# Finer interleaving of the Gram and MLP steps for the last batch tiles, with the last tile's first layer accumulated in the transpose banks

A Trainium2 kernel in raw Bass, reviewed for correctness before it was run.

## The reference

~~~python
import numpy as np
import jax
import jax.numpy as jnp
def _softmax(x, axis=-1):
    return jax.nn.softmax(x, axis=axis)
def _gelu(x):
    return jax.nn.gelu(x, approximate=True)
def _silu(x):
    return jax.nn.silu(x)
def _sigmoid(x):
    return jax.nn.sigmoid(x)
def _layernorm(x, axis=-1, eps=1e-05):
    m = jnp.mean(x, axis=axis, keepdims=True)
    v = jnp.var(x, axis=axis, keepdims=True)
    return (x - m) / jnp.sqrt(v + eps)
def _scatter_add(tgt, idx, src, axis=0):
    return tgt.at[idx].add(src)
def _segment_sum(src, seg, n):
    return jax.ops.segment_sum(src, seg, n)
kernel_name = 'mk_dlrm_tower_d1_rec_r8_3ec779'
def setup_inputs(seed: int=0):
    np.random.seed(seed)
    _w = jnp.asarray
    def _rec_inputs():
        import jax
        import jax.numpy as jnp
        _tk = jax.random.key(seed)
        dense_ctx = jax.random.normal(jax.random.fold_in(_tk, 190), (512, 16), jnp.float32)
        ids = jnp.stack([jax.random.randint(jax.random.fold_in(_tk, 200 + f), (512,), 0, v, jnp.int32) for f, v in enumerate([12500, 1250, 12500, 1000, 125000, 1250, 1000, 1000, 1000, 1000, 1250, 12500, 12500, 12500, 1250, 12500, 12500, 1250, 1000, 1000, 1250, 1250, 12500, 1250, 1250, 1000, 1000, 1250, 1250, 1000, 1000, 1250])], axis=1)
        tbl_0 = 0.05 * jax.random.normal(jax.random.fold_in(_tk, 500 + 0), (12500, 128), jnp.float32)
        tbl_1 = 0.05 * jax.random.normal(jax.random.fold_in(_tk, 500 + 1), (1250, 128), jnp.float32)
        tbl_2 = 0.05 * jax.random.normal(jax.random.fold_in(_tk, 500 + 2), (12500, 128), jnp.float32)
        tbl_3 = 0.05 * jax.random.normal(jax.random.fold_in(_tk, 500 + 3), (1000, 128), jnp.float32)
        tbl_4 = 0.05 * jax.random.normal(jax.random.fold_in(_tk, 500 + 4), (125000, 128), jnp.float32)
        tbl_5 = 0.05 * jax.random.normal(jax.random.fold_in(_tk, 500 + 5), (1250, 128), jnp.float32)
        tbl_6 = 0.05 * jax.random.normal(jax.random.fold_in(_tk, 500 + 6), (1000, 128), jnp.float32)
        tbl_7 = 0.05 * jax.random.normal(jax.random.fold_in(_tk, 500 + 7), (1000, 128), jnp.float32)
        tbl_8 = 0.05 * jax.random.normal(jax.random.fold_in(_tk, 500 + 8), (1000, 128), jnp.float32)
        tbl_9 = 0.05 * jax.random.normal(jax.random.fold_in(_tk, 500 + 9), (1000, 128), jnp.float32)
        tbl_10 = 0.05 * jax.random.normal(jax.random.fold_in(_tk, 500 + 10), (1250, 128), jnp.float32)
        tbl_11 = 0.05 * jax.random.normal(jax.random.fold_in(_tk, 500 + 11), (12500, 128), jnp.float32)
        tbl_12 = 0.05 * jax.random.normal(jax.random.fold_in(_tk, 500 + 12), (12500, 128), jnp.float32)
        tbl_13 = 0.05 * jax.random.normal(jax.random.fold_in(_tk, 500 + 13), (12500, 128), jnp.float32)
        tbl_14 = 0.05 * jax.random.normal(jax.random.fold_in(_tk, 500 + 14), (1250, 128), jnp.float32)
        tbl_15 = 0.05 * jax.random.normal(jax.random.fold_in(_tk, 500 + 15), (12500, 128), jnp.float32)
        tbl_16 = 0.05 * jax.random.normal(jax.random.fold_in(_tk, 500 + 16), (12500, 128), jnp.float32)
        tbl_17 = 0.05 * jax.random.normal(jax.random.fold_in(_tk, 500 + 17), (1250, 128), jnp.float32)
        tbl_18 = 0.05 * jax.random.normal(jax.random.fold_in(_tk, 500 + 18), (1000, 128), jnp.float32)
        tbl_19 = 0.05 * jax.random.normal(jax.random.fold_in(_tk, 500 + 19), (1000, 128), jnp.float32)
        tbl_20 = 0.05 * jax.random.normal(jax.random.fold_in(_tk, 500 + 20), (1250, 128), jnp.float32)
        tbl_21 = 0.05 * jax.random.normal(jax.random.fold_in(_tk, 500 + 21), (1250, 128), jnp.float32)
        tbl_22 = 0.05 * jax.random.normal(jax.random.fold_in(_tk, 500 + 22), (12500, 128), jnp.float32)
        tbl_23 = 0.05 * jax.random.normal(jax.random.fold_in(_tk, 500 + 23), (1250, 128), jnp.float32)
        tbl_24 = 0.05 * jax.random.normal(jax.random.fold_in(_tk, 500 + 24), (1250, 128), jnp.float32)
        tbl_25 = 0.05 * jax.random.normal(jax.random.fold_in(_tk, 500 + 25), (1000, 128), jnp.float32)
        tbl_26 = 0.05 * jax.random.normal(jax.random.fold_in(_tk, 500 + 26), (1000, 128), jnp.float32)
        tbl_27 = 0.05 * jax.random.normal(jax.random.fold_in(_tk, 500 + 27), (1250, 128), jnp.float32)
        tbl_28 = 0.05 * jax.random.normal(jax.random.fold_in(_tk, 500 + 28), (1250, 128), jnp.float32)
        tbl_29 = 0.05 * jax.random.normal(jax.random.fold_in(_tk, 500 + 29), (1000, 128), jnp.float32)
        tbl_30 = 0.05 * jax.random.normal(jax.random.fold_in(_tk, 500 + 30), (1000, 128), jnp.float32)
        tbl_31 = 0.05 * jax.random.normal(jax.random.fold_in(_tk, 500 + 31), (1250, 128), jnp.float32)
        _rk = jax.random.fold_in(_tk, 7)
        W_top1 = 0.0441942 * jax.random.normal(jax.random.fold_in(_tk, 801), (512, 512), jnp.float32)
        W_top2 = 0.0441942 * jax.random.normal(jax.random.fold_in(_tk, 802), (512, 256), jnp.float32)
        W_top3 = 0.0625 * jax.random.normal(jax.random.fold_in(_tk, 803), (256, 1), jnp.float32)
        b_top1 = jnp.zeros((512,), jnp.float32)
        b_top2 = jnp.zeros((256,), jnp.float32)
        return (dense_ctx, ids, tbl_0, tbl_1, tbl_2, tbl_3, tbl_4, tbl_5, tbl_6, tbl_7, tbl_8, tbl_9, tbl_10, tbl_11, tbl_12, tbl_13, tbl_14, tbl_15, tbl_16, tbl_17, tbl_18, tbl_19, tbl_20, tbl_21, tbl_22, tbl_23, tbl_24, tbl_25, tbl_26, tbl_27, tbl_28, tbl_29, tbl_30, tbl_31, W_top1, b_top1, W_top2, b_top2, W_top3)
    dense_ctx, ids, tbl_0, tbl_1, tbl_2, tbl_3, tbl_4, tbl_5, tbl_6, tbl_7, tbl_8, tbl_9, tbl_10, tbl_11, tbl_12, tbl_13, tbl_14, tbl_15, tbl_16, tbl_17, tbl_18, tbl_19, tbl_20, tbl_21, tbl_22, tbl_23, tbl_24, tbl_25, tbl_26, tbl_27, tbl_28, tbl_29, tbl_30, tbl_31, W_top1, b_top1, W_top2, b_top2, W_top3 = _rec_inputs()
    def _L0_rec_setup():
        import jax, jax.numpy as jnp
        import numpy as np
        B, F, D = (2048, 32, 128)
        key = jax.random.key(seed)
        inputs = jax.random.normal(key, (B, F, D), dtype=jnp.float32)
        return {'inputs': inputs}
    _L0_rec_all = _L0_rec_setup()
    _L0_rec_in = {k: v for k, v in _L0_rec_all.items() if k in ()}
    del _L0_rec_all
    return {'dense_ctx': dense_ctx, 'ids': ids, 'tbl_0': tbl_0, 'tbl_1': tbl_1, 'tbl_2': tbl_2, 'tbl_3': tbl_3, 'tbl_4': tbl_4, 'tbl_5': tbl_5, 'tbl_6': tbl_6, 'tbl_7': tbl_7, 'tbl_8': tbl_8, 'tbl_9': tbl_9, 'tbl_10': tbl_10, 'tbl_11': tbl_11, 'tbl_12': tbl_12, 'tbl_13': tbl_13, 'tbl_14': tbl_14, 'tbl_15': tbl_15, 'tbl_16': tbl_16, 'tbl_17': tbl_17, 'tbl_18': tbl_18, 'tbl_19': tbl_19, 'tbl_20': tbl_20, 'tbl_21': tbl_21, 'tbl_22': tbl_22, 'tbl_23': tbl_23, 'tbl_24': tbl_24, 'tbl_25': tbl_25, 'tbl_26': tbl_26, 'tbl_27': tbl_27, 'tbl_28': tbl_28, 'tbl_29': tbl_29, 'tbl_30': tbl_30, 'tbl_31': tbl_31, 'W_top1': W_top1, 'b_top1': b_top1, 'W_top2': W_top2, 'b_top2': b_top2, 'W_top3': W_top3}
def reference(dense_ctx, ids, tbl_0, tbl_1, tbl_2, tbl_3, tbl_4, tbl_5, tbl_6, tbl_7, tbl_8, tbl_9, tbl_10, tbl_11, tbl_12, tbl_13, tbl_14, tbl_15, tbl_16, tbl_17, tbl_18, tbl_19, tbl_20, tbl_21, tbl_22, tbl_23, tbl_24, tbl_25, tbl_26, tbl_27, tbl_28, tbl_29, tbl_30, tbl_31, W_top1, b_top1, W_top2, b_top2, W_top3):
    import jax
    import jax.numpy as jnp
    def _L0_rec_ref(inputs):
        import jax, jax.numpy as jnp
        import numpy as np
        B, F, D = (2048, 32, 128)
        dot_products = jnp.einsum('bfd,bgd->bfg', inputs, inputs)
        num_feas = inputs.shape[1]
        iu, ju = jnp.triu_indices(num_feas, k=1)
        return dot_products[:, iu, ju]
    e = jnp.stack([tbl_0[ids[:, 0]], tbl_1[ids[:, 1]], tbl_2[ids[:, 2]], tbl_3[ids[:, 3]], tbl_4[ids[:, 4]], tbl_5[ids[:, 5]], tbl_6[ids[:, 6]], tbl_7[ids[:, 7]], tbl_8[ids[:, 8]], tbl_9[ids[:, 9]], tbl_10[ids[:, 10]], tbl_11[ids[:, 11]], tbl_12[ids[:, 12]], tbl_13[ids[:, 13]], tbl_14[ids[:, 14]], tbl_15[ids[:, 15]], tbl_16[ids[:, 16]], tbl_17[ids[:, 17]], tbl_18[ids[:, 18]], tbl_19[ids[:, 19]], tbl_20[ids[:, 20]], tbl_21[ids[:, 21]], tbl_22[ids[:, 22]], tbl_23[ids[:, 23]], tbl_24[ids[:, 24]], tbl_25[ids[:, 25]], tbl_26[ids[:, 26]], tbl_27[ids[:, 27]], tbl_28[ids[:, 28]], tbl_29[ids[:, 29]], tbl_30[ids[:, 30]], tbl_31[ids[:, 31]]], axis=1)
    z = _L0_rec_ref(e)
    z = z.reshape(z.shape[0], -1)
    h = jnp.concatenate([z, dense_ctx], axis=1)
    h = jnp.maximum(h @ W_top1 + b_top1, 0.0)
    h = jnp.maximum(h @ W_top2 + b_top2, 0.0)
    y = h @ W_top3
    return y
_drawn_inputs = setup_inputs
def setup_inputs(seed=0):
    import zlib
    import numpy as np
    out = dict(_drawn_inputs(seed))
    spreads = {'b_top1': (0.0, 0.1), 'b_top2': (0.0, 0.1)}
    factors = {}
    for name, (base, spread) in spreads.items():
        noise = np.random.default_rng([zlib.crc32(name.encode()), seed]).standard_normal(out[name].shape)
        drawn = base * np.exp(spread * noise) if base else spread * noise
        out[name] = jnp.asarray(drawn.astype(out[name].dtype))
    for name, factor in factors.items():
        out[name] = (out[name] * factor).astype(out[name].dtype)
    return out
~~~

## The kernel before

This version passed the check below.

~~~python
import concourse.bass as bass
from concourse import mybir
from contextlib import ExitStack
BATCH = 512
DIM = 128
DENSE = 16
P = 128
TILES = BATCH // P
QUADRANTS = 4
HID1, HID2 = 512, 256
H1B, H2B = HID1 // P, HID2 // P
QUADS = P // QUADRANTS
GQ = 8
GROUNDS = QUADS // GQ
TGROUP = 4
HALF = 16
SELECT_ROWS = 1000
MOST_SELECTED = 11
def feature_runs(features):
    runs = []
    for f in features:
        if runs and runs[-1][-1] == f - 1 and len(runs[-1]) < TGROUP:
            runs[-1].append(f)
        else:
            runs.append([f])
    return runs
def pair_row(a, b):
    return a * (2 * NF - a - 1) // 2 + b - a - 1
NF = 2 * HALF
SLOTS = HALF // QUADRANTS
def w1_pieces():
    pieces = []
    for m in range(HALF):
        j, c = m // SLOTS, m % SLOTS
        pieces.append((32 * j + m + 1, 1, HALF - 1, c, 1, pair_row(m, m + 1)))
        if m < HALF - 1:
            pieces.append((32 * j + HALF + m + 1, 1, HALF - 1 - m, c, 1, pair_row(HALF + m, HALF + m + 1)))
        pieces.append((32 * j + m, 32, 1, c, SLOTS - c, pair_row(m, HALF + m)))
        if j < QUADRANTS - 1:
            pieces.append((32 * (j + 1) + m, 32, QUADRANTS - 1 - j, 0, SLOTS, pair_row(m, HALF + SLOTS * (j + 1))))
    return pieces
def dlrm_tower(nc, dense, ids, tables, w1, b1, w2, b2, w3, y):
    fp32 = mybir.dt.float32
    fp32r = mybir.dt.float32r
    i32 = mybir.dt.int32
    ACT = mybir.ActivationFunctionType
    ALU = mybir.AluOpType
    selected = [f for f in range(NF) if tables[f].shape[0] == SELECT_ROWS][:MOST_SELECTED]
    gathered = [f for f in range(NF) if f not in selected]
    S, G = len(selected), len(gathered)
    RP = 8
    RH = RP // 2
    TPART = SELECT_ROWS // RP
    assert TPART * RP == SELECT_ROWS and TPART <= P
    runs = feature_runs(gathered)
    NR = len(runs)
    OH = 4
    TB = 3
    pieces = w1_pieces()
    ctx = ExitStack()
    with ctx:
        def sb(name, shape, dt=fp32):
            return ctx.enter_context(nc.sbuf_tensor(name, shape, dt))
        def pb(name, shape):
            return ctx.enter_context(nc.psum_tensor(name, shape, fp32))
        def sem(name):
            return ctx.enter_context(nc.semaphore(name))
        idx = sb("idx", [P, TILES, NF], i32)
        idf = sb("idf", [P, TILES, NF])
        idr = sb("idr", [P, TILES, NF], fp32r)
        idT = sb("idT", [P, BATCH], fp32r)
        emb = sb("emb", [P, TILES, G, DIM])
        embT = sb("embT", [P, BATCH, NF])
        ident = sb("ident", [P, P])
        identr = sb("identr", [P, P], fp32r)
        zeros = sb("zeros", [P, 1])
        first_row = sb("first_row", [P, 1])
        gap = sb("gap", [P, HALF], i32)
        above = sb("above", [P, HALF], i32)
        mask = sb("mask", [P, HALF], i32)
        table = sb("table", [P, TB, RP, DIM])
        hi = sb("hi", [P, 2, RP, DIM], fp32r)
        lo = sb("lo", [P, 2, RP, DIM], fp32r)
        idb = sb("idb", [P, 2, BATCH])
        onehot = sb("onehot", [P, OH, BATCH], fp32r)
        den = sb("den", [P, TILES, DENSE])
        den32 = sb("den32", [DENSE, BATCH])
        w1den = sb("w1den", [DENSE, HID1])
        den_parts = sb("den_parts", [P, BATCH], fp32r)
        w1den_parts = sb("w1den_parts", [P, HID1], fp32r)
        w1s = sb("w1s", [P, SLOTS, HID1])
        w2s = sb("w2s", [P, H1B, HID2])
        w3s = sb("w3s", [P, H2B])
        b1s = sb("b1s", [P, H1B])
        b2s = sb("b2s", [P, H2B])
        zT = sb("zT", [P, 2, SLOTS, P])
        h1 = sb("h1", [P, 2, H1B, P])
        h2 = sb("h2", [P, 2, H2B, P])
        ys = sb("ys", [1, BATCH])
        tp = [pb(f"tp{i}", [P, TGROUP, P]) for i in range(2)]
        gram = [pb(f"gram{i}", [P, GQ, P]) for i in range(2)]
        mlp = [pb(f"mlp{i}", [P, 4, P]) for i in range(2)]
        def mlp_bank(t, half):
            return mlp[(t + half) % 2]
        sel_ps = [gram[0][:, 4 * i:4 * i + 4, :].rearrange("p a b -> p (a b)") for i in range(2)]
        idb_ps = [gram[1][:, 4 * i:4 * i + 4, :].rearrange("p a b -> p (a b)") for i in range(2)]
        idx_in = sem("idx_in")
        rows_in = [[sem(f"rows_in_{t}_{g}") for g in range(NR)] for t in range(TILES)]
        table_in = [[sem(f"table_in_{i}_{h}") for h in range(2)] for i in range(TB)]
        zeros_ready = sem("zeros_ready")
        ident_zero = sem("ident_zero")
        ident_ready = sem("ident_ready")
        first_ready = sem("first_ready")
        gap_ready = sem("gap_ready")
        above_ready = sem("above_ready")
        mask_ready = sem("mask_ready")
        identr_ready = sem("identr_ready")
        idf_ready = sem("idf_ready")
        idT_zero = sem("idT_zero")
        idT_full = sem("idT_full")
        idT_ready = sem("idT_ready")
        parts_zero = sem("parts_zero")
        denT_full = sem("denT_full")
        den32_ready = sem("den32_ready")
        den_hi_ready = sem("den_hi_ready")
        den_lo_ready = sem("den_lo_ready")
        w1den_in = sem("w1den_in")
        w1_zero_act = sem("w1_zero_act")
        w1_zero_dve = sem("w1_zero_dve")
        w1_in = sem("w1_in")
        w_in = sem("w_in")
        den_in = sem("den_in")
        hi_ready = sem("hi_ready")
        lo_ready = sem("lo_ready")
        idb_full = sem("idb_full")
        idb_ready = sem("idb_ready")
        onehot_ready = sem("onehot_ready")
        onehot_used = sem("onehot_used")
        sel_out = sem("sel_out")
        tp_full = sem("tp_full")
        tp_out = sem("tp_out")
        gram_full = sem("gram_full")
        gram_merged = sem("gram_merged")
        gram_dve_out = sem("gram_dve_out")
        gram_act_out = sem("gram_act_out")
        l1_full = sem("l1_full")
        l1_out = sem("l1_out")
        l2_full = sem("l2_full")
        l2_out = sem("l2_out")
        l3_full = sem("l3_full")
        l3_out = sem("l3_out")
        y_out = sem("y_out")
        block = ctx.enter_context(nc.Block())
        STEPS = [("gram", 0), ("gram", 1), ("layer1", 0), ("layer23", 0), ("gram", 2), ("layer1", 1), ("layer23", 1),
                 ("layer1", 2), ("gram", 3), ("layer23", 2), ("layer1", 3), ("layer23", 3)]
        def runs_before_rounds(t):
            return [0, 1] if t == 0 else []
        def runs_after_round(t, r):
            if t + 1 == TILES:
                return []
            return list(range(NR))[2 * r + 2:2 * r + 4] if t == 0 else [r]
        def runs_after_rounds(t):
            return list(range(GROUNDS, NR)) if 0 < t < TILES - 1 else []
        @block.sync
        def _(sp):
            def load_w1(piece):
                p, step, n, c, m, row = piece
                sp.dma_start(w1s[p:p + step * (n - 1) + 1:step, c:c + m, :],
                             w1[row:row + n * m, :].rearrange("(a k) n -> a k n", k=m)).then_inc(w1_in, 16)
            sp.dma_start(idx[:, :, :], ids.rearrange("(t p) f -> p t f", p=P)).then_inc(idx_in, 16)
            per_turn = 5
            for x in range(S):
                if x >= TB:
                    sp.wait_ge(hi_ready, 2 * (x - TB + 1))
                    sp.wait_ge(lo_ready, 2 * (x - TB + 1))
                src = tables[selected[x]].rearrange("(p c) d -> p c d", c=RP)
                for h in range(2):
                    sp.dma_start(table[0:TPART, x % TB, RH * h:RH * (h + 1), :], src[:, RH * h:RH * (h + 1), :]
                                 ).then_inc(table_in[x % TB][h], 16)
                if x == 0:
                    sp.dma_start(den[:, :, :], dense.rearrange("(t p) f -> p t f", p=P)).then_inc(den_in, 16)
                    row = pair_row(NF - 2, NF - 1) + 1
                    sp.dma_start(w1den[0:DENSE, :], w1[row:row + DENSE, :]).then_inc(w1den_in, 16)
                if x == TB:
                    sp.wait_ge(w1_zero_act, 1)
                    sp.wait_ge(w1_zero_dve, 1)
                if x >= TB:
                    for piece in pieces[per_turn * (x - TB):per_turn * (x - TB + 1)]:
                        load_w1(piece)
            for piece in pieces[per_turn * (S - TB):]:
                load_w1(piece)
            sp.dma_start(w2s[:, :, :], w2.rearrange("(k p) n -> p k n", p=P)).then_inc(w_in, 16)
            with nc.allow_non_contiguous_dma(reason="short vectors"):
                sp.dma_start(w3s[:, :], w3.rearrange("(k p) o -> p (k o)", p=P)).then_inc(w_in, 16)
                sp.dma_start(b1s[:, :], b1.rearrange("(k p) -> p k", p=P)).then_inc(w_in, 16)
                sp.dma_start(b2s[:, :], b2.rearrange("(k p) -> p k", p=P)).then_inc(w_in, 16)
            sp.wait_ge(l3_out, TILES)
            sp.dma_start(y.rearrange("b o -> o b"), ys[:, :]).then_inc(y_out, 16)
            sp.wait_ge(y_out, 16)
        @block.gpsimd
        def _(pool):
            pool.memset(zeros[:, :], 0.0).then_inc(zeros_ready, 1)
            pool.memset(ident[:, :], 0.0).then_inc(ident_zero, 1)
            pool.wait_ge(ident_zero, 1)
            pool.affine_select(out=ident[:, :], in_=ident[:, :], compare_op=ALU.not_equal, fill=1.0,
                               base=0, pattern=[[-1, P]], channel_multiplier=1).then_inc(ident_ready, 1)
            pool.iota(first_row[:, :], pattern=[[0, 1]], base=0, channel_multiplier=-RP,
                      allow_small_or_imprecise_dtypes=True).then_inc(first_ready, 1)
            pool.wait_ge(first_ready, 1)
            for s in range(QUADRANTS):
                if s >= 1:
                    pool.wait_ge(gap_ready, s)
                pool.iota(gap[32 * s:32 * s + 32, :], pattern=[[-1, HALF]], base=0,
                          channel_multiplier=1).then_inc(gap_ready, 1)
            pool.wait_ge(idx_in, 16)
            for t in range(TILES):
                for g in range(NR):
                    for f in runs[g]:
                        pool.indirect_dma_start(emb[:, t, gathered.index(f), :], None, tables[f][:, :],
                                                bass.IndirectOffsetOnAxis(idx[:, t, f:f + 1], 0)
                                                ).then_inc(rows_in[t][g], 16)
        def gram_copy(engine, copy, t, r, quadrants, done):
            src = gram[(t * GROUNDS + r) % 2]
            dst = zT[:, t % 2, :, :].rearrange("p c (q s) -> p s q c", s=QUADRANTS)
            for s in quadrants:
                for j in range(QUADRANTS):
                    c0 = NF * s + HALF + SLOTS * j
                    last = copy(dst[32 * j:32 * j + 32, s, GQ * r:GQ * (r + 1), :],
                                src[32 * s:32 * s + 32, :, c0:c0 + SLOTS])
            last.then_inc(done, 1)
        @block.vector
        def _(dve):
            nc.vector.memset(w1s[:, 0:2, :], 0.0).then_inc(w1_zero_dve, 1)
            nc.vector.memset(idT[:, :].bitcast(fp32), 0.0).then_inc(idT_zero, 1)
            nc.vector.memset(den_parts[:, :].bitcast(fp32), 0.0).then_inc(parts_zero, 1)
            dve.wait_ge(idx_in, 16)
            nc.vector.tensor_copy(idr[:, :, :], idx[:, :, :]).then_inc(idf_ready, 1)
            nc.vector.tensor_copy(idf[:, :, :], idx[:, :, :]).then_inc(idf_ready, 1)
            dve.wait_ge(ident_ready, 1)
            nc.vector.tensor_copy(identr[:, :], ident[:, :]).then_inc(identr_ready, 1)
            dve.wait_ge(gap_ready, QUADRANTS)
            nc.vector.tensor_scalar(above[:, :], gap[:, :], 1.0, None, ALU.is_ge).then_inc(above_ready, 1)
            dve.wait_ge(above_ready, 1)
            nc.vector.scalar_tensor_tensor(out=mask[:, :], in0=gap[:, :], scalar=float(HALF - 1), in1=above[:, :],
                                           op0=ALU.is_le, op1=ALU.mult).then_inc(mask_ready, 1)
            def split_lo(x, h):
                dve.wait_ge(hi_ready, 2 * x + h + 1)
                if x >= 2:
                    dve.wait_ge(onehot_used, RP * (x - 1))
                part = slice(RH * h, RH * (h + 1))
                nc.vector.tensor_tensor(lo[0:TPART, x % 2, part, :], table[0:TPART, x % TB, part, :],
                                        hi[0:TPART, x % 2, part, :].bitcast(fp32), ALU.subtract
                                        ).then_inc(lo_ready, 1)
            def make_onehot(x, c):
                k = x * RP + c
                if k >= OH:
                    dve.wait_ge(onehot_used, k - OH + 1)
                nc.vector.tensor_scalar(onehot[0:TPART, k % OH, :], idb[0:TPART, x % 2, :], float(c), None,
                                        ALU.is_equal).then_inc(onehot_ready, 1)
            def split_dense_lo():
                dve.wait_ge(den_hi_ready, 4)
                for q in (2, 3):
                    nc.vector.tensor_tensor(den_parts[32 * q:32 * q + DENSE, :], den32[:, :],
                                            den_parts[0:DENSE, :].bitcast(fp32), ALU.subtract
                                            ).then_inc(den_lo_ready, 1)
                for q in (1, 3):
                    nc.vector.tensor_tensor(w1den_parts[32 * q:32 * q + DENSE, :], w1den[:, :],
                                            w1den_parts[0:DENSE, :].bitcast(fp32), ALU.subtract
                                            ).then_inc(den_lo_ready, 1)
            for x in range(S):
                split_lo(x, 0)
                dve.wait_ge(idb_ready, x + 1)
                for c in range(RH):
                    make_onehot(x, c)
                split_lo(x, 1)
                for c in range(RH, RP):
                    make_onehot(x, c)
            dve.wait_ge(mask_ready, 1)
            def take_gram(t):
                for r in range(GROUNDS):
                    n = t * GROUNDS + r
                    dve.wait_ge(gram_full, n + 1)
                    blocks = gram[n % 2][:, :, :].rearrange("p q (s f) -> p (q s) f", s=QUADRANTS)
                    nc.vector.copy_predicated(blocks[:, :, HALF:NF],
                                              mask[:, :].unsqueeze(1).broadcast_to([P, GQ * QUADRANTS, HALF]),
                                              blocks[:, :, 0:HALF]).then_inc(gram_merged, 1)
                    dve.wait_ge(gram_merged, n + 1)
                    if t >= 2:
                        dve.wait_ge(l1_full, 2 * (t - 1))
                    gram_copy(dve, nc.vector.tensor_copy, t, r, (0, 1), gram_dve_out)
            def take_layer1(t):
                if t == 0:
                    dve.wait_ge(w_in, 64)
                for hb in range(H1B):
                    dve.wait_ge(l1_full, 2 * t + hb // 2 + 1)
                    nc.vector.tensor_scalar(h1[:, t % 2, hb, :], mlp_bank(t, hb // 2)[:, hb % 2, :],
                                            b1s[:, hb:hb + 1], 0.0, ALU.add, ALU.max).then_inc(l1_out, 1)
            def take_layer23(t):
                for ob in range(H2B):
                    dve.wait_ge(l2_full, H2B * t + ob + 1)
                    nc.vector.tensor_scalar(h2[:, t % 2, ob, :], mlp_bank(t, ob)[:, 2, :], b2s[:, ob:ob + 1], 0.0,
                                            ALU.add, ALU.max).then_inc(l2_out, 1)
                dve.wait_ge(l3_full, t + 1)
                nc.vector.tensor_copy(ys[0:1, t * P:(t + 1) * P], mlp_bank(t, 0)[0:1, 3, :]).then_inc(l3_out, 1)
            split_dense_lo()
            for step, t in STEPS:
                {"gram": take_gram, "layer1": take_layer1, "layer23": take_layer23}[step](t)
        def early_runs(x):
            return [x - 1] if 1 <= x <= NR else []
        @block.scalar
        def _(act):
            def tp_copy(t, g):
                act.wait_ge(tp_full, t * NR + g + 1)
                n, f = len(runs[g]), runs[g][0]
                nc.scalar.copy(embT[:, t * P:(t + 1) * P, f:f + n],
                               tp[g % 2][:, 0:n, :].rearrange("p f b -> p b f")).then_inc(tp_out, 1)
            def split_hi(x, h):
                act.wait_ge(table_in[x % TB][h], 16 * (x // TB + 1))
                if x >= 2:
                    act.wait_ge(onehot_used, RP * (x - 1))
                part = slice(RH * h, RH * (h + 1))
                nc.scalar.copy(hi[0:TPART, x % 2, part, :], table[0:TPART, x % TB, part, :]).then_inc(hi_ready, 1)
            def spread_ids(x):
                act.wait_ge(idb_full, x + 1)
                if x >= 2:
                    act.wait_ge(onehot_ready, RP * (x - 1))
                nc.scalar.activation(idb[:, x % 2, :], idb_ps[x % 2], ACT.Identity,
                                     bias=first_row[:, 0:1]).then_inc(idb_ready, 1)
            act.wait_ge(zeros_ready, 1)
            nc.scalar.activation(w1s[:, 2:SLOTS, :].rearrange("p c n -> p (c n)"),
                                 zeros[:, 0:1].broadcast_to([P, 2 * HID1]), ACT.Identity).then_inc(w1_zero_act, 1)
            nc.scalar.activation(w1den_parts[:, :], zeros[:, 0:1].broadcast_to([P, HID1]), ACT.Identity
                                 ).then_inc(parts_zero, 1)
            split_hi(0, 0)
            act.wait_ge(first_ready, 1)
            spread_ids(0)
            split_hi(0, 1)
            act.wait_ge(idT_zero, 1)
            act.wait_ge(idT_full, 1)
            nc.scalar.copy(idT[0:NF, :], mlp[0][0:NF, :, :].rearrange("p a b -> p (a b)")).then_inc(idT_ready, 1)
            for x in range(S):
                if x + 1 < S:
                    split_hi(x + 1, 0)
                    spread_ids(x + 1)
                    split_hi(x + 1, 1)
                for g in early_runs(x):
                    tp_copy(0, g)
                if x == 0:
                    act.wait_ge(denT_full, 1)
                    nc.scalar.copy(den32[:, :], mlp[1][0:DENSE, :, :].rearrange("p a b -> p (a b)")
                                   ).then_inc(den32_ready, 1)
                if 3 <= x < 5:
                    act.wait_ge(parts_zero, 2)
                    act.wait_ge(den32_ready, 1)
                    q = (0, 1)[x - 3]
                    nc.scalar.copy(den_parts[32 * q:32 * q + DENSE, :], den32[:, :]).then_inc(den_hi_ready, 1)
                if 5 <= x < 7:
                    act.wait_ge(w1den_in, 16)
                    q = (0, 2)[x - 5]
                    nc.scalar.copy(w1den_parts[32 * q:32 * q + DENSE, :], w1den[:, :]).then_inc(den_hi_ready, 1)
                act.wait_ge(onehot_used, RP * (x + 1))
                nc.scalar.copy(embT[:, :, selected[x]], sel_ps[x % 2]).then_inc(sel_out, 1)
            for g in range(S - 1, NR):
                tp_copy(0, g)
            for t in range(TILES):
                for g in runs_before_rounds(t):
                    tp_copy(t + 1, g)
                for r in range(GROUNDS):
                    act.wait_ge(gram_merged, t * GROUNDS + r + 1)
                    if t >= 2:
                        act.wait_ge(l1_full, 2 * (t - 1))
                    gram_copy(act, nc.scalar.copy, t, r, (2, 3), gram_act_out)
                    for g in runs_after_round(t, r):
                        tp_copy(t + 1, g)
                for g in runs_after_rounds(t):
                    tp_copy(t + 1, g)
        @block.tensor
        def _(pe):
            def transposes(t, g):
                pe.wait_ge(rows_in[t][g], 16 * len(runs[g]))
                k = t * NR + g
                if k >= 2:
                    pe.wait_ge(tp_out, k - 1)
                for i, f in enumerate(runs[g]):
                    last = nc.tensor.transpose(tp[g % 2][:, i, :], emb[:, t, gathered.index(f), :], ident[:, :])
                last.then_inc(tp_full, 1)
            def broadcast_ids(x):
                if x >= 2:
                    pe.wait_ge(idb_ready, x - 1)
                if x == 1:
                    pe.wait_ge(idT_ready, 1)
                f = selected[x]
                nc.tensor.matmul(idb_ps[x % 2], identr[:, f:f + 1].broadcast_to([P, P]), idT[:, :],
                                 start=True, stop=True).then_inc(idb_full, 1)
            def warm_up(n):
                nc.tensor.matmul(tp[0][:, 0:n, :], ident[:, :], ident[:, :].unsqueeze(1).broadcast_to([P, n, P]),
                                 start=True, stop=True)
            pe.wait_ge(ident_ready, 1)
            warm_up(4)
            pe.wait_ge(identr_ready, 1)
            pe.wait_ge(idf_ready, 2)
            for t in range(TILES):
                last = nc.tensor.matmul(idb_ps[0][:, t * P:(t + 1) * P],
                                        idr[:, t, selected[0]:selected[0] + 1].broadcast_to([P, P]), identr[:, :],
                                        start=True, stop=True)
            last.then_inc(idb_full, 1)
            for t in range(TILES):
                last = nc.tensor.transpose(mlp[0][0:NF, t, :], idf[:, t, :], ident[:, :])
            last.then_inc(idT_full, 1)
            warm_up(2)
            for x in range(S):
                if x >= 2:
                    pe.wait_ge(sel_out, x - 1)
                for c in range(RP):
                    k = x * RP + c
                    if c == 1 and x + 1 < S:
                        broadcast_ids(x + 1)
                    if c % RH == 0:
                        pe.wait_ge(hi_ready, 2 * x + c // RH + 1)
                        pe.wait_ge(lo_ready, 2 * x + c // RH + 1)
                    pe.wait_ge(onehot_ready, k + 1)
                    nc.tensor.matmul(sel_ps[x % 2], hi[0:TPART, x % 2, c, :], onehot[0:TPART, k % OH, :],
                                     start=(c == 0), stop=False)
                    nc.tensor.matmul(sel_ps[x % 2], lo[0:TPART, x % 2, c, :], onehot[0:TPART, k % OH, :],
                                     start=False, stop=(c == RP - 1)).then_inc(onehot_used, 1)
                if x == 0:
                    pe.wait_ge(den_in, 16)
                    for t in range(TILES):
                        last = nc.tensor.transpose(mlp[1][0:DENSE, t, :], den[:, t, :], ident[:, :])
                    last.then_inc(denT_full, 1)
                for g in early_runs(x):
                    transposes(0, g)
            for g in range(S - 1, NR):
                transposes(0, g)
            def gram_rounds(t):
                pe.wait_ge(tp_out, (t + 1) * NR)
                pe.wait_ge(sel_out, S)
                for r in range(GROUNDS):
                    n = t * GROUNDS + r
                    if n >= 2:
                        pe.wait_ge(gram_dve_out, n - 1)
                        pe.wait_ge(gram_act_out, n - 1)
                    for i in range(GQ):
                        b = t * P + QUADRANTS * (GQ * r + i)
                        quad = embT[:, b:b + QUADRANTS, :].rearrange("p s f -> p (s f)")
                        last = nc.tensor.matmul(gram[n % 2][:, i, :], quad, quad, start=True, stop=True)
                    last.then_inc(gram_full, 1)
                    for g in runs_after_round(t, r):
                        transposes(t + 1, g)
            def layer1(t):
                if t == 0:
                    pe.wait_ge(w1_in, 16 * len(pieces))
                    pe.wait_ge(w_in, 64)
                    pe.wait_ge(den_lo_ready, 4)
                    pe.wait_ge(den32_ready, 1)
                if t >= 1:
                    pe.wait_ge(l2_out, H2B * t)
                pe.wait_ge(gram_dve_out, (t + 1) * GROUNDS)
                pe.wait_ge(gram_act_out, (t + 1) * GROUNDS)
                for hb in range(H1B):
                    out, cols = mlp_bank(t, hb // 2)[:, hb % 2, :], slice(hb * P, (hb + 1) * P)
                    if hb == 2 and t >= 1:
                        pe.wait_ge(l3_out, t)
                    nc.tensor.matmul(out, w1den_parts[:, cols], den_parts[:, t * P:(t + 1) * P],
                                     start=True, stop=False)
                    for c in range(SLOTS):
                        last = nc.tensor.matmul(out, w1s[:, c, cols], zT[:, t % 2, c, :],
                                                start=False, stop=(c == SLOTS - 1))
                    if hb % 2:
                        last.then_inc(l1_full, 1)
                        fill("layer1", t, hb // 2)
            def layer23(t):
                for ob in range(H2B):
                    for hb in range(H1B):
                        if ob == 0:
                            pe.wait_ge(l1_out, H1B * t + max(hb + 1, 2))
                        last = nc.tensor.matmul(mlp_bank(t, ob)[:, 2, :], w2s[:, hb, ob * P:(ob + 1) * P], h1[:, t % 2, hb, :],
                                                start=(hb == 0), stop=(hb == H1B - 1))
                    last.then_inc(l2_full, 1)
                fill("layer23", t, 0)
                for ob in range(H2B):
                    pe.wait_ge(l2_out, H2B * t + ob + 1)
                    last = nc.tensor.matmul(mlp_bank(t, 0)[0:1, 3, :], w3s[:, ob:ob + 1], h2[:, t % 2, ob, :],
                                            start=(ob == 0), stop=(ob == H2B - 1))
                last.then_inc(l3_full, 1)
            FILLS = {("layer1", 0): (0, 2), ("layer23", 0): (2,),
                     ("layer1", 1): (0, 2), ("layer23", 1): (1,), ("layer1", 2): (1, 0)}
            todo = []
            def fill(step, t, point):
                for _ in range(FILLS.get((step, t), (0, 0))[point]):
                    tile, g = todo.pop(0)
                    transposes(tile, g)
            for step, t in STEPS:
                if step == "gram":
                    assert not todo
                    for g in runs_before_rounds(t):
                        transposes(t + 1, g)
                    gram_rounds(t)
                    todo += [(t + 1, g) for g in runs_after_rounds(t)]
                elif step == "layer1":
                    layer1(t)
                else:
                    layer23(t)
_INS = (['dense_ctx', 'ids'] + [f'tbl_{f}' for f in range(32)]
        + ['W_top1', 'b_top1', 'W_top2', 'b_top2', 'W_top3'])
def kernel(**inputs):
    import numpy as _np
    import concourse.bacc as _bacc
    from concourse import mybir as _mybir
    from concourse.bass_utils import run_bass_kernel_spmd as _run
    nc = _bacc.Bacc("TRN2", target_bir_lowering=False, num_devices=1)
    arrays, args = {}, {}
    for name in _INS:
        a = _np.ascontiguousarray(inputs[name])
        arrays[f"in_{name}"] = a
        args[name] = nc.dram_tensor(f"in_{name}", a.shape, _mybir.dt.from_np(a.dtype), kind="ExternalInput").ap()
    y = nc.dram_tensor("out_y", (BATCH, 1), _mybir.dt.float32, kind="ExternalOutput").ap()
    dlrm_tower(nc, args['dense_ctx'], args['ids'], [args[f'tbl_{f}'] for f in range(32)],
               args['W_top1'], args['b_top1'], args['W_top2'], args['b_top2'], args['W_top3'], y)
    r = _run(nc, [arrays], core_ids=[0])
    return r.results[0]["out_y"]
~~~

## The change

The change breaks the Gram and MLP schedule into single Gram rounds, layer-1 halves, layer 2 and layer 3, so that the tail of the kernel can be interleaved more closely. Tile 2's second layer-1 half now sits between Gram rounds of tile 3. Tile 3's first layer starts before tile 2's third layer, because its outputs go to the two `tp` banks, which no transpose needs any more. The last tile's layer 2 runs both output blocks over the first two hidden blocks before the last two, so that it can begin while the second half is still being evacuated.

~~~diff
--- before.py
+++ after.py
@@ -101,8 +101,11 @@
         gram = [pb(f"gram{i}", [P, GQ, P]) for i in range(2)]
         mlp = [pb(f"mlp{i}", [P, 4, P]) for i in range(2)]
         def mlp_bank(t, half):
             return mlp[(t + half) % 2]
+        def l1_block(t, hb):
+            bank = mlp_bank(t, hb // 2) if t + 1 < TILES else tp[hb // 2]
+            return bank[:, hb % 2, :]
         sel_ps = [gram[0][:, 4 * i:4 * i + 4, :].rearrange("p a b -> p (a b)") for i in range(2)]
         idb_ps = [gram[1][:, 4 * i:4 * i + 4, :].rearrange("p a b -> p (a b)") for i in range(2)]
         idx_in = sem("idx_in")
         rows_in = [[sem(f"rows_in_{t}_{g}") for g in range(NR)] for t in range(TILES)]
@@ -150,10 +153,15 @@
         l3_full = sem("l3_full")
         l3_out = sem("l3_out")
         y_out = sem("y_out")
         block = ctx.enter_context(nc.Block())
-        STEPS = [("gram", 0), ("gram", 1), ("layer1", 0), ("layer23", 0), ("gram", 2), ("layer1", 1), ("layer23", 1),
-                 ("layer1", 2), ("gram", 3), ("layer23", 2), ("layer1", 3), ("layer23", 3)]
+        STEPS = ([("gram", 0, r) for r in range(GROUNDS)] + [("gram", 1, r) for r in range(GROUNDS)]
+                 + [("layer1", 0, 0), ("layer1", 0, 1), ("layer2", 0, None), ("layer3", 0, None)]
+                 + [("gram", 2, r) for r in range(GROUNDS)]
+                 + [("layer1", 1, 0), ("layer1", 1, 1), ("layer2", 1, None), ("layer3", 1, None), ("layer1", 2, 0)]
+                 + [("gram", 3, 0), ("gram", 3, 1), ("layer1", 2, 1), ("gram", 3, 2), ("gram", 3, 3)]
+                 + [("layer2", 2, None), ("layer1", 3, 0), ("layer3", 2, None), ("layer1", 3, 1)]
+                 + [("layer2", 3, None), ("layer3", 3, None)])
         def runs_before_rounds(t):
             return [0, 1] if t == 0 else []
         def runs_after_round(t, r):
             if t + 1 == TILES:
@@ -275,37 +283,38 @@
                 split_lo(x, 1)
                 for c in range(RH, RP):
                     make_onehot(x, c)
             dve.wait_ge(mask_ready, 1)
-            def take_gram(t):
-                for r in range(GROUNDS):
-                    n = t * GROUNDS + r
-                    dve.wait_ge(gram_full, n + 1)
-                    blocks = gram[n % 2][:, :, :].rearrange("p q (s f) -> p (q s) f", s=QUADRANTS)
-                    nc.vector.copy_predicated(blocks[:, :, HALF:NF],
-                                              mask[:, :].unsqueeze(1).broadcast_to([P, GQ * QUADRANTS, HALF]),
-                                              blocks[:, :, 0:HALF]).then_inc(gram_merged, 1)
-                    dve.wait_ge(gram_merged, n + 1)
-                    if t >= 2:
-                        dve.wait_ge(l1_full, 2 * (t - 1))
-                    gram_copy(dve, nc.vector.tensor_copy, t, r, (0, 1), gram_dve_out)
-            def take_layer1(t):
-                if t == 0:
+            def take_gram(t, r):
+                n = t * GROUNDS + r
+                dve.wait_ge(gram_full, n + 1)
+                blocks = gram[n % 2][:, :, :].rearrange("p q (s f) -> p (q s) f", s=QUADRANTS)
+                nc.vector.copy_predicated(blocks[:, :, HALF:NF],
+                                          mask[:, :].unsqueeze(1).broadcast_to([P, GQ * QUADRANTS, HALF]),
+                                          blocks[:, :, 0:HALF]).then_inc(gram_merged, 1)
+                dve.wait_ge(gram_merged, n + 1)
+                if t >= 2:
+                    dve.wait_ge(l1_full, 2 * (t - 1))
+                gram_copy(dve, nc.vector.tensor_copy, t, r, (0, 1), gram_dve_out)
+            def take_layer1(t, half):
+                if t == 0 and half == 0:
                     dve.wait_ge(w_in, 64)
-                for hb in range(H1B):
-                    dve.wait_ge(l1_full, 2 * t + hb // 2 + 1)
-                    nc.vector.tensor_scalar(h1[:, t % 2, hb, :], mlp_bank(t, hb // 2)[:, hb % 2, :],
+                dve.wait_ge(l1_full, 2 * t + half + 1)
+                for hb in (2 * half, 2 * half + 1):
+                    nc.vector.tensor_scalar(h1[:, t % 2, hb, :], l1_block(t, hb),
                                             b1s[:, hb:hb + 1], 0.0, ALU.add, ALU.max).then_inc(l1_out, 1)
-            def take_layer23(t):
+            def take_layer2(t, _):
                 for ob in range(H2B):
                     dve.wait_ge(l2_full, H2B * t + ob + 1)
                     nc.vector.tensor_scalar(h2[:, t % 2, ob, :], mlp_bank(t, ob)[:, 2, :], b2s[:, ob:ob + 1], 0.0,
                                             ALU.add, ALU.max).then_inc(l2_out, 1)
+            def take_layer3(t, _):
                 dve.wait_ge(l3_full, t + 1)
                 nc.vector.tensor_copy(ys[0:1, t * P:(t + 1) * P], mlp_bank(t, 0)[0:1, 3, :]).then_inc(l3_out, 1)
             split_dense_lo()
-            for step, t in STEPS:
-                {"gram": take_gram, "layer1": take_layer1, "layer23": take_layer23}[step](t)
+            take = {"gram": take_gram, "layer1": take_layer1, "layer2": take_layer2, "layer3": take_layer3}
+            for step, t, part in STEPS:
+                take[step](t, part)
         def early_runs(x):
             return [x - 1] if 1 <= x <= NR else []
         @block.scalar
         def _(act):
@@ -431,77 +440,80 @@
                 for g in early_runs(x):
                     transposes(0, g)
             for g in range(S - 1, NR):
                 transposes(0, g)
-            def gram_rounds(t):
-                pe.wait_ge(tp_out, (t + 1) * NR)
-                pe.wait_ge(sel_out, S)
-                for r in range(GROUNDS):
-                    n = t * GROUNDS + r
-                    if n >= 2:
-                        pe.wait_ge(gram_dve_out, n - 1)
-                        pe.wait_ge(gram_act_out, n - 1)
-                    for i in range(GQ):
-                        b = t * P + QUADRANTS * (GQ * r + i)
-                        quad = embT[:, b:b + QUADRANTS, :].rearrange("p s f -> p (s f)")
-                        last = nc.tensor.matmul(gram[n % 2][:, i, :], quad, quad, start=True, stop=True)
-                    last.then_inc(gram_full, 1)
-                    for g in runs_after_round(t, r):
+            def gram_round(t, r):
+                if r == 0:
+                    assert not todo
+                    for g in runs_before_rounds(t):
                         transposes(t + 1, g)
-            def layer1(t):
-                if t == 0:
+                    pe.wait_ge(tp_out, (t + 1) * NR)
+                    pe.wait_ge(sel_out, S)
+                n = t * GROUNDS + r
+                if n >= 2:
+                    pe.wait_ge(gram_dve_out, n - 1)
+                    pe.wait_ge(gram_act_out, n - 1)
+                for i in range(GQ):
+                    b = t * P + QUADRANTS * (GQ * r + i)
+                    quad = embT[:, b:b + QUADRANTS, :].rearrange("p s f -> p (s f)")
+                    last = nc.tensor.matmul(gram[n % 2][:, i, :], quad, quad, start=True, stop=True)
+                last.then_inc(gram_full, 1)
+                for g in runs_after_round(t, r):
+                    transposes(t + 1, g)
+                if r == GROUNDS - 1:
+                    todo.extend((t + 1, g) for g in runs_after_rounds(t))
+            def layer1(t, half):
+                if t == 0 and half == 0:
                     pe.wait_ge(w1_in, 16 * len(pieces))
                     pe.wait_ge(w_in, 64)
                     pe.wait_ge(den_lo_ready, 4)
                     pe.wait_ge(den32_ready, 1)
-                if t >= 1:
-                    pe.wait_ge(l2_out, H2B * t)
-                pe.wait_ge(gram_dve_out, (t + 1) * GROUNDS)
-                pe.wait_ge(gram_act_out, (t + 1) * GROUNDS)
-                for hb in range(H1B):
-                    out, cols = mlp_bank(t, hb // 2)[:, hb % 2, :], slice(hb * P, (hb + 1) * P)
-                    if hb == 2 and t >= 1:
-                        pe.wait_ge(l3_out, t)
+                if half == 0:
+                    if 1 <= t < TILES - 1:
+                        pe.wait_ge(l2_out, H2B * t)
+                    if t == TILES - 1:
+                        pe.wait_ge(tp_out, TILES * NR)
+                    pe.wait_ge(gram_dve_out, (t + 1) * GROUNDS)
+                    pe.wait_ge(gram_act_out, (t + 1) * GROUNDS)
+                elif 1 <= t < TILES - 1:
+                    pe.wait_ge(l3_out, t)
+                for hb in (2 * half, 2 * half + 1):
+                    out, cols = l1_block(t, hb), slice(hb * P, (hb + 1) * P)
                     nc.tensor.matmul(out, w1den_parts[:, cols], den_parts[:, t * P:(t + 1) * P],
                                      start=True, stop=False)
                     for c in range(SLOTS):
                         last = nc.tensor.matmul(out, w1s[:, c, cols], zT[:, t % 2, c, :],
                                                 start=False, stop=(c == SLOTS - 1))
-                    if hb % 2:
-                        last.then_inc(l1_full, 1)
-                        fill("layer1", t, hb // 2)
-            def layer23(t):
-                for ob in range(H2B):
-                    for hb in range(H1B):
-                        if ob == 0:
-                            pe.wait_ge(l1_out, H1B * t + max(hb + 1, 2))
-                        last = nc.tensor.matmul(mlp_bank(t, ob)[:, 2, :], w2s[:, hb, ob * P:(ob + 1) * P], h1[:, t % 2, hb, :],
-                                                start=(hb == 0), stop=(hb == H1B - 1))
-                    last.then_inc(l2_full, 1)
-                fill("layer23", t, 0)
+                last.then_inc(l1_full, 1)
+            def layer2(t, _):
+                order = [(ob, hb) for ob in range(H2B) for hb in range(H1B)]
+                if t == TILES - 1:
+                    order.sort(key=lambda block: block[1] // 2)
+                    pe.wait_ge(l2_out, H2B * t)
+                    pe.wait_ge(l3_out, t)
+                for i, (ob, hb) in enumerate(order):
+                    if t < TILES - 1 and i < H1B:
+                        pe.wait_ge(l1_out, H1B * t + max(hb + 1, 2))
+                    elif t == TILES - 1 and ob == 0:
+                        pe.wait_ge(l1_out, H1B * t + hb + 1)
+                    last = nc.tensor.matmul(mlp_bank(t, ob)[:, 2, :], w2s[:, hb, ob * P:(ob + 1) * P],
+                                            h1[:, t % 2, hb, :], start=(hb == 0), stop=(hb == H1B - 1))
+                    if hb == H1B - 1:
+                        last.then_inc(l2_full, 1)
+            def layer3(t, _):
                 for ob in range(H2B):
                     pe.wait_ge(l2_out, H2B * t + ob + 1)
                     last = nc.tensor.matmul(mlp_bank(t, 0)[0:1, 3, :], w3s[:, ob:ob + 1], h2[:, t % 2, ob, :],
                                             start=(ob == 0), stop=(ob == H2B - 1))
                 last.then_inc(l3_full, 1)
-            FILLS = {("layer1", 0): (0, 2), ("layer23", 0): (2,),
-                     ("layer1", 1): (0, 2), ("layer23", 1): (1,), ("layer1", 2): (1, 0)}
+            FILLS = {("layer1", 0, 1): 2, ("layer2", 0, None): 2,
+                     ("layer1", 1, 1): 2, ("layer2", 1, None): 1, ("layer1", 2, 0): 1}
             todo = []
-            def fill(step, t, point):
-                for _ in range(FILLS.get((step, t), (0, 0))[point]):
-                    tile, g = todo.pop(0)
-                    transposes(tile, g)
-            for step, t in STEPS:
-                if step == "gram":
-                    assert not todo
-                    for g in runs_before_rounds(t):
-                        transposes(t + 1, g)
-                    gram_rounds(t)
-                    todo += [(t + 1, g) for g in runs_after_rounds(t)]
-                elif step == "layer1":
-                    layer1(t)
-                else:
-                    layer23(t)
+            do = {"gram": gram_round, "layer1": layer1, "layer2": layer2, "layer3": layer3}
+            for step, t, part in STEPS:
+                do[step](t, part)
+                for _ in range(FILLS.get((step, t, part), 0)):
+                    transposes(*todo.pop(0))
 _INS = (['dense_ctx', 'ids'] + [f'tbl_{f}' for f in range(32)]
         + ['W_top1', 'b_top1', 'W_top2', 'b_top2', 'W_top3'])
 def kernel(**inputs):
     import numpy as _np
~~~

## The check

The check is the build for the chip, then a run in the instruction-level simulator with its race detector on. The run must end, and the outputs must be finite and agree with the reference within bounds. The ways it can end:

A. it passes
B. a data race: two accesses to the same memory (SBUF, PSUM or DRAM) that nothing orders, a PSUM bank conflict among them
C. a semaphore race: a wait that different increments can meet, or an increment or clear that is not ordered with a wait and can change what the wait sees
D. deadlock or hang: instructions wait on each other for ever, whether the build finds the cycle, the simulator stops, or the run times out
E. NaN or inf turns up in an output or on the way
F. wrong values: finite, but they differ from the reference by more than the check allows
G. a read of memory that was never written or still holds another tile's data, or an access out of bounds
H. the build refuses the kernel: no space, an operand or instruction that the hardware rules do not allow, or a check of the builder such as low-precision accumulation
I. the chip stops the program with an error

## The review, before the run

The shapes that matter are `GROUNDS` = 4, `TILES` = 4, `H1B` = 4, `H2B` = 2. There are 21 gathered features in `NR` = 8 runs.

**`tp` banks as layer-1 output (t = 3).** These get the least trust, because they gain a new writer and a new reader.
- Before, PE transposes wrote them and ACT's `tp_copy` read them.
- All 32 runs increment `tp_full` and `tp_out` once each. `layer1(3, 0)` waits `pe.wait_ge(tp_out, TILES * NR)`, which is 32, so ACT's last read is over. Half 1 follows on PE and inherits that.
- DVE reads `tp[0]` after `l1_full` >= 7 and `tp[1]` after >= 8. PE fills `tp[1]` while DVE reads `tp[0]`, which is another bank. Nothing writes either bank afterwards.

**`mlp` banks.** `mlp_bank(t, half)` alternates between them.
- `layer1(2,0)` writes `mlp[0]` after `l2_out` >= 4, which covers tile 1's `ob` 1 read of that bank. Tile 1's layer-3 result is in `mlp[1]`.
- `layer1(2,1)` writes `mlp[1]` after `l3_out` >= 2.
- `layer2(2)` writes `mlp[0]` after `l1_out` >= 10. It writes `mlp[1]` only after the wait for 12 at `hb` = 3.
- `layer3(2)` writes `mlp[0][0:1, 3]` after `l2_out` >= 5, while DVE may read `mlp[1]`.
- `layer2(3)` uses `mlp[1]` for `ob` 0 and `mlp[0]` for `ob` 1. It waits `l2_out` >= 6 and `l3_out` >= 3, the last reads of the two banks.
- `layer3(3)` writes `mlp[1]` after `l2_out` >= 7, while DVE may read `mlp[0]`.

**Interleaved accumulation groups.** The sorted order is (0,0),(0,1),(1,0),(1,1),(0,2),(0,3),(1,2),(1,3). Two groups are open at once. The Trainium skill's PSUM page says a starting matmul clears the written bits of its whole bank in the quadrants it touches. The two groups lie in different banks and nothing else starts there between, so both sums survive.
- The `l1_out` waits are 13, 14, 15, 16 at `ob` 0. Each `ob` 1 matmul follows a wait that already covers its `hb`.
- `l2_full` rises at (0,3) and then (1,3), the order in which DVE waits for 7 and 8.

**`zT`, `h1`, `h2`.**
- Gram 3 fills `zT[:, 1]` after `l1_full` >= 4, when `layer1(1)` has read it. The delayed `layer1(2,1)` reads `zT[:, 0]`, complete since `gram_dve_out` and `gram_act_out` reached 12.
- `h1[:, 1]` is rewritten after `l1_full` >= 7, which PE raises after `layer2(1)`.
- `h2[:, 1]` is rewritten after `l2_full` >= 7, which follows `layer3(1)`.

**Deadlock.** PE and DVE walk the same `STEPS`.
- Gram 3 rounds 2 and 3 wait for 13 and 14 Gram copies. DVE makes its share before it reaches `take_layer1(2,1)`, whose `l1_full` of 6 is issued ahead of round 2.
- ACT depends only on `gram_merged`, `tp_full` and an old `l1_full`, so it follows.
- `layer1(3,0)` needs 16 copies, and DVE takes all of Gram 3 before `take_layer2(2)`.
- `layer3(2)` needs `l2_out` of 6, and `take_layer2(2)` precedes `take_layer1(3,0)`.
- `layer2(3)` needs `l3_out` of 3, and `take_layer3(2)` precedes `take_layer1(3,1)`.
- No cycle is left.

**Fills.** Each of tiles 2 and 3 leaves four runs in `todo`. `FILLS` drains 2+2 and 2+1+1, so `assert not todo` holds at every `r == 0`. The PE order of transposes matches ACT's `tp_copy` order as before.

**Gram banks.** Round n still waits for n-1 copies from both engines.

**Counts at the end.** `l1_full` reaches 8, `l1_out` 16, `l2_out` 8 and `l3_out` 4. The output DMA waits for 4. Each of these has one incrementing engine.

**Numerics and build.** The products are the same, each sum keeps its order over `hb`, and no dtype changes. `fill` has no caller left, `todo` is defined before the loop runs, and `l1_block` slices lie within `[P, 4, P]`. PSUM use stays at eight banks.

Chances: A 0.93, B 0.025, C 0.005, D 0.015, E 0.003, F 0.01, G 0.004, H 0.006, I 0.002.

Forecast: A

## The result

The version passed the check.

## Why

The version before the change passed the same check, so only the new schedule, the new home of the last tile's first layer and the split of layer 2 had to be shown safe. No run with a part left out is shown. Each slip below is worked out from the code and is not run.

**The `tp` banks.** `l1_block(t, hb)` sends tile 3's hidden blocks 0 and 1 to `tp[0]` and blocks 2 and 3 to `tp[1]`. ACT's `tp_copy` reads these banks for 8 runs in each of 4 tiles, so `tp_out` ends at 32. PE waits for 32 twice. `gram_round(3, 0)` holds at `pe.wait_ge(tp_out, (t + 1) * NR)`, and `layer1(3, 0)` repeats it as `pe.wait_ge(tp_out, TILES * NR)`. Dropping the second wait would therefore change nothing. A transpose still left in `todo` for tile 3 would have mattered, but `FILLS` drains 2+1+1 = 4 runs before `assert not todo`.

**The `mlp` banks at tile 3.** Layer 2 writes `mlp[1]` for `ob` 0 and `mlp[0]` for `ob` 1. DVE's last read of `mlp[0]` before that is tile 2's layer-3 result, and `pe.wait_ge(l3_out, t)` with t = 3 orders it. This wait carries real weight. DVE raises `l1_out` to 14 in `take_layer1(3, 0)`, before `take_layer3(2)`, so the `l1_out` waits at `hb` 0 and 1 do not cover that read. Without the `l3_out` wait, the first `ob` 1 matmul could meet it in `mlp[0]` (not run). The `l2_out` wait for 6 beside it was already met in `layer3(2)`.

**The shorter `l1_out` wait.** Tiles 0 to 2 wait for `max(hb + 1, 2)`, because layer 2 writes the bank from which DVE still reads hidden block 1. Tile 3 waits only for `hb + 1`. The bank no longer calls for the longer wait, since tile 3's layer-1 sums lie in `tp`. The `l3_out` wait of 3 also implies `l1_out` of 14 already, because DVE runs `take_layer1(3, 0)` before `take_layer3(2)`. The move to `tp` matters for blocks 2 and 3: with those sums left in `mlp`, the first `ob` 1 matmul could write `mlp[0]` while DVE reads them there (not run).

**Two open sums.** The stable sort gives (0,0), (0,1), (1,0), (1,1), (0,2), (0,3), (1,2), (1,3). The `ob` 1 sum starts while the `ob` 0 sum is unfinished. `mlp_bank(t, ob)` puts them in different banks, so the second `start=(hb == 0)` leaves the first sum's written bits alone. In different columns of one bank, (0,2) would have overwritten what `hb` 0 and 1 had summed (not run). The `ob` 1 matmuls carry no wait of their own, and each follows an `ob` 0 wait for the same `hb`.

**Progress.** PE and DVE walk the same `STEPS`. `layer3(2)` stands before `layer2(3)`, so the third `l3_out` can arrive before PE needs it. In the reverse order PE would wait in `layer2(3)` for an increment that its own later `layer3(2)` makes possible, and the kernel would hang (not run).

**Delayed tile 2.** `layer1(2, 1)` reads `zT[:, 0]` while tile 3's rounds fill `zT[:, 1]`. Those writes wait for `l1_full` of 4, which `layer1(1, 1)` raises.

The pass does not show which waits were ever close to being needed, nor whether the finer schedule saves time.

## On a chip

The simulator pass leaves open whether the new overlap gains any time on a chip, and no timing is shown. The bank separation argued from the code is what the Trainium skill's PSUM page asks for, since it says that two engines in one bank and quadrant at once raise an error and spoil data, but no chip run is shown. Nothing shown settles whether the unchanged `fp32r` arithmetic rounds on the chip as it does in the simulator.

## The review in hindsight

The review forecast a pass and was right. Two steps decided it. It listed the sorted order of `layer2(3)` and placed its two open sums in different banks, and it followed `l3_out` through the DVE order to show that `take_layer3(2)` comes before `take_layer1(3,1)`.

Two of its statements are true but do not separate needed waits from repeated ones. The review credits `pe.wait_ge(tp_out, TILES * NR)` with ending ACT's reads of `tp`. PE had already waited for 32 in `gram_round(3, 0)`, at `pe.wait_ge(tp_out, (t + 1) * NR)`. In the same way it lists `l2_out` >= 6 beside `l3_out` >= 3 as equals, although `layer3(2)` had already waited for 6. Only the `l3_out` wait is new protection there.

The review also passed over why tile 3 may drop `max(hb + 1, 2)`. It checked the numbers 13 to 16, but did not say that the `l3_out` wait already implies 14, nor that the early `ob` 1 matmuls could meet DVE's reads of blocks 2 and 3 if layer 1 still shared banks with layer 2.

## What to carry to other kernels

When a result moves to another PSUM bank, list the last reader of the new bank and look again at every wait that was sized for the old one, since some can shrink and others become necessary. When a loop order is changed so that two sums are open at once, check that a start in one cannot clear the written bits of the other; on trn2 a start clears them over its whole bank in each quadrant it writes. When steps are reordered, separate the waits that protect something from those an earlier wait on the same engine already covers, and follow each needed increment to a step that comes before its waiter.
